# A change to a kernel

A Trainium2 kernel in raw Bass. Each change is traced through the code before it is run; then its result is given, and at the end why.

## The inputs

From the reference program:

~~~python
kernel_name = 'mk_rec_standalone_d1_rec_r8_748985'
_drawn_inputs = setup_inputs
def setup_inputs(seed: int=0):
    np.random.seed(seed)
    _w = jnp.asarray
    def _rec_inputs():
        import jax
        import jax.numpy as jnp
        _rk = jax.random.key(seed)
        r_movie_id = jax.random.randint(jax.random.fold_in(_rk, 1), (2048, 1), 145, 999883, jnp.int32)
        r_target_movie_id = jax.random.randint(jax.random.fold_in(_rk, 2), (2048, 1), 238, 999973, jnp.int32)
        return (r_movie_id, r_target_movie_id)
    r_movie_id, r_target_movie_id = _rec_inputs()
    def _L0_rec_setup():
        import jax, jax.numpy as jnp
        import numpy as np
        VOCAB = 125000
        EMBED = 64
        BATCH = 1024
        NUM_SAMPLED = 1024
        NEG_INF = -1000000000.0
        def _log_uniform_expected_count(ids, num_sampled, range_max):
            idsf = ids.astype(jnp.float32)
            p = (jnp.log(idsf + 2.0) - jnp.log(idsf + 1.0)) / jnp.log(float(range_max) + 1.0)
            return -jnp.expm1(num_sampled * jnp.log1p(-p))
        key = jax.random.key(seed)
        k1, k2, k3, k4, k5, k6 = jax.random.split(key, 6)
        movie_id = jax.random.randint(k1, (BATCH, 1), 0, VOCAB, dtype=jnp.int32)
        target_movie_id = jax.random.randint(k2, (BATCH, 1), 0, VOCAB, dtype=jnp.int32)
        sampled_ids = jax.random.randint(k3, (NUM_SAMPLED,), 0, VOCAB, dtype=jnp.int32)
        front_emb = jax.random.normal(k4, (VOCAB, EMBED), dtype=jnp.float32) * 0.05
        after_emb = jax.random.normal(k5, (VOCAB, EMBED), dtype=jnp.float32) * 0.05
        after_bias = jax.random.normal(k6, (VOCAB,), dtype=jnp.float32) * 0.05
        return {'movie_id': movie_id, 'target_movie_id': target_movie_id, 'sampled_ids': sampled_ids, 'front_emb': front_emb, 'after_emb': after_emb, 'after_bias': after_bias}
    _L0_rec_all = _L0_rec_setup()
    _L0_rec_in = {k: v for k, v in _L0_rec_all.items() if k in ('sampled_ids', 'front_emb', 'after_emb', 'after_bias')}
    del _L0_rec_all
    return {'r_movie_id': r_movie_id, 'r_target_movie_id': r_target_movie_id, 'L0_rec_sampled_ids': _L0_rec_in['sampled_ids'], 'L0_rec_front_emb': _L0_rec_in['front_emb'], 'L0_rec_after_emb': _L0_rec_in['after_emb'], 'L0_rec_after_bias': _L0_rec_in['after_bias']}
def setup_inputs(seed=0):
    import zlib
    import numpy as np
    out = dict(_drawn_inputs(seed))
    spreads = {}
    factors = {'L0_rec_front_emb': 8.0, 'L0_rec_after_emb': 8.0, 'L0_rec_after_bias': 7.005}
    for name, (base, spread) in spreads.items():
        noise = np.random.default_rng([zlib.crc32(name.encode()), seed]).standard_normal(out[name].shape)
        drawn = base * np.exp(spread * noise) if base else spread * noise
        out[name] = jnp.asarray(drawn.astype(out[name].dtype))
    for name, factor in factors.items():
        out[name] = (out[name] * factor).astype(out[name].dtype)
    return out
~~~

## The kernel

This version passes the check below.

~~~python
import math
import numpy as np
import concourse.bass as bass
from concourse import mybir
from concourse.alu_op_type import AluOpType as ALU
from contextlib import ExitStack
P = 128
VOCAB = 125000
EMBED = 64
AUG = EMBED + 1
SAMPLES = 1024
BATCH = 2048
SAMPLE_TILES = SAMPLES // P
TILES = BATCH // P
NEG_INF = -1e9
SLOTS = 4
PAIR = 2
QUARTERS = 4
GROUP = 4
BANK = 512
CORR = SAMPLE_TILES + TILES
SQRT_HALF = 0.70710677
LOG_P = (0.070376836, -0.1151461, 0.116769984)
LOG_Q = (-0.12420141, 0.14249323, -0.16668057)
LOG_R = (0.20000714, -0.24999994, 0.3333333)
LN2_LOW, LN2_HIGH = -0.00021219444, 0.6933594
def log_uniform_loss(nc, ids, sample_row, front, after, out):
    f32, i32 = mybir.dt.float32, mybir.dt.int32
    ACT = mybir.ActivationFunctionType
    AX = mybir.AxisListType
    ctx = ExitStack()
    with ctx:
        def sb(name, shape, dt=f32):
            return ctx.enter_context(nc.sbuf_tensor(name, shape, dt))
        def sem(name):
            return ctx.enter_context(nc.semaphore(name))
        LAB = SAMPLE_TILES
        MOV = SAMPLE_TILES + TILES
        COLS = MOV + TILES
        id_cols = sb("id_cols", [P, COLS], i32)
        wrap = sb("wrap", [P, COLS])
        wrapped = sb("wrapped", [P, COLS])
        rows = sb("rows", [P, COLS], i32)
        label = sb("label", [P, TILES])
        neg_label = sb("neg_label", [P, TILES])
        sample_ids = sb("sample_ids", [P, SAMPLES], i32)
        ident = sb("ident", [P, P])
        big = sb("big", [P, 1])
        ln_big = sb("ln_big", [P, 1])
        w_rows = sb("w_rows", [P, SAMPLE_TILES, AUG])
        x_rows = sb("x_rows", [P, TILES, AUG])
        t_rows = sb("t_rows", [P, TILES, AUG])
        f32r = mybir.dt.float32r
        w_high = sb("w_high", [P, SAMPLE_TILES, 2, EMBED], f32r)
        w_low = sb("w_low", [P, SAMPLE_TILES, 2, EMBED], f32r)
        wT_high = sb("wT_high", [P, SAMPLES], f32r)
        wT_low = sb("wT_low", [P, SAMPLES], f32r)
        x_split = sb("x_split", [P, 2, PAIR, 2, EMBED], f32r)
        xT = sb("xT", [P, 2, PAIR * P], f32r)
        b_cols = sb("b_cols", [P, SAMPLE_TILES])
        b_split = sb("b_split", [P, SAMPLE_TILES, 2], f32r)
        b_parts = sb("b_parts", [P, SAMPLES], f32r)
        ones = sb("ones", [P, P], f32r)
        masks = sb("masks", [P, TILES, SAMPLES])
        prod = sb("prod", [P, TILES, AUG])
        x12 = sb("x12", [P, 2 * CORR])
        expo = sb("expo", [P, 2 * CORR], i32)
        mant_i = sb("mant_i", [P, 2 * CORR], i32)
        small = sb("small", [P, 2 * CORR])
        expf = sb("expf", [P, 2 * CORR])
        mk = sb("mk", [P, 2 * CORR])
        r = sb("r", [P, 2 * CORR])
        r2 = sb("r2", [P, 2 * CORR])
        r3 = sb("r3", [P, 2 * CORR])
        pa = sb("pa", [P, 2 * CORR])
        pq = sb("pq", [P, 2 * CORR])
        pr = sb("pr", [P, 2 * CORR])
        half = sb("half", [P, 2 * CORR])
        logs = sb("logs", [P, 2 * CORR])
        diff = sb("diff", [P, CORR])
        tt = sb("tt", [P, CORR])
        ser = sb("ser", [P, CORR])
        et = sb("et", [P, CORR])
        quot = sb("quot", [P, CORR])
        sel = sb("sel", [P, CORR], i32)
        neg_id = sb("neg_id", [P, CORR])
        log_count = sb("log_count", [P, CORR])
        row_max = sb("row_max", [P, 2, TILES])
        sums = sb("sums", [P, TILES])
        dots = sb("dots", [P, TILES])
        top = sb("top", [P, TILES])
        shifted = sb("shifted", [P, 2, TILES])
        weights = sb("weights", [P, 2, TILES])
        total = sb("total", [P, TILES])
        log_total = sb("log_total", [P, TILES])
        loss = sb("loss", [P, TILES])
        logits = ctx.enter_context(nc.psum_tensor("logits", [P, SLOTS, SAMPLES], f32))
        ids_in = sem("ids_in")
        row_in = sem("row_in")
        rows_ok = sem("rows_ok")
        consts_ok = sem("consts_ok")
        ident_step = sem("ident_step")
        ident_ok = sem("ident_ok")
        labels_ok = sem("labels_ok")
        w_in = [sem(f"w_in{q}") for q in range(QUARTERS)]
        x_in = [sem(f"x_in{k}") for k in range(2)]
        t_in = [sem(f"t_in{k}") for k in range(GROUP)]
        step = sem("step")
        t_ready = sem("t_ready")
        et_ok = sem("et_ok")
        quot_ok = sem("quot_ok")
        log_count_ok = sem("log_count_ok")
        w_high_ok = sem("w_high_ok")
        w_low_ok = sem("w_low_ok")
        w_turned = sem("w_turned")
        wT_high_ok = sem("wT_high_ok")
        wT_low_ok = sem("wT_low_ok")
        b_split_ok = sem("b_split_ok")
        b_turned = sem("b_turned")
        b_parts_ok = sem("b_parts_ok")
        x_high_ok = sem("x_high_ok")
        x_low_ok = sem("x_low_ok")
        x_turned = sem("x_turned")
        xT_ok = sem("xT_ok")
        logits_ok = sem("logits_ok")
        act_mask = sem("act_mask")
        act_square = sem("act_square")
        dve_mask = sem("dve_mask")
        max_ok = sem("max_ok")
        exp_ok = sem("exp_ok")
        dot_ok = sem("dot_ok")
        shifted_ok = sem("shifted_ok")
        weights_ok = sem("weights_ok")
        total_ok = sem("total_ok")
        log_ok = sem("log_ok")
        loss_ok = sem("loss_ok")
        out_ok = sem("out_ok")
        on_act = lambda t: t % 2 == 0
        act_masks = [t for t in range(TILES) if on_act(t)]
        dve_masks = [t for t in range(TILES) if not on_act(t)]
        block = ctx.enter_context(nc.Block())
        @block.sync
        def _(sp):
            sp.dma_start(id_cols[:, :], ids).then_inc(ids_in, 16)
            sp.dma_start(sample_ids[:, :], sample_row.rearrange("(a n) -> a n", a=1).to_broadcast([P, SAMPLES])).then_inc(row_in, 16)
            sp.wait_ge(loss_ok, 1)
            sp.dma_start(out.rearrange("(p t) -> p t", t=TILES), loss[:, :]).then_inc(out_ok, 16)
            sp.wait_ge(out_ok, 16)
        @block.gpsimd
        def _(pool):
            pool.memset(ident[:, :], 0.0).then_inc(ident_step, 1)
            pool.memset(x_rows[:, :, EMBED], 1.0).then_inc(consts_ok, 1)
            pool.memset(ones[:, :].bitcast(f32), 1.0).then_inc(consts_ok, 1)
            pool.memset(b_parts[:, :].bitcast(f32), 0.0).then_inc(consts_ok, 1)
            pool.wait_ge(ident_step, 1)
            pool.affine_select(out=ident[:, :], in_=ident[:, :], compare_op=ALU.not_equal, fill=1.0,
                               base=0, pattern=[[-1, P]], channel_multiplier=1).then_inc(ident_ok, 1)
            def gather(dst, table, col):
                return pool.indirect_dma_start(dst, None, table,
                                               bass.IndirectOffsetOnAxis(ap=rows[:, col:col + 1], axis=0))
            def x_pair(u):
                if u >= 2:
                    pool.wait_ge(x_in[u % 2], 32 * (u // 2))
                for t in (2 * u, 2 * u + 1):
                    gather(x_rows[:, t, 0:EMBED], front, MOV + t).then_inc(x_in[u % 2], 16)
            def true_row(t):
                g, k = divmod(t, GROUP)
                if g:
                    pool.wait_ge(t_in[k], 16 * g)
                gather(t_rows[:, t, :], after, LAB + t).then_inc(t_in[k], 16)
            pool.wait_ge(rows_ok, 1)
            x_pair(0)
            for j in range(SAMPLE_TILES):
                gather(w_rows[:, j, :], after, j).then_inc(w_in[j // 2], 16)
            x_pair(1)
            for u in range(2, TILES // 2):
                x_pair(u)
                true_row(u - 2)
            for t in range(TILES // 2 - 2, TILES):
                true_row(t)
        @block.tensor
        def _(pe):
            pe.wait_ge(ident_ok, 1)
            pe.wait_ge(consts_ok, 3)
            def turn_x(u):
                pe.wait_ge(x_low_ok, u + 1)
                if u >= 2:
                    pe.wait_ge(exp_ok, 2 * u - 3)
                for i in range(PAIR):
                    m = nc.tensor.transpose(logits[:, 2 * u % SLOTS, i * P:(i + 1) * P],
                                            x_split[:, u % 2, i].rearrange("p a d -> p (a d)").bitcast(f32), ident[:, :])
                m.then_inc(x_turned, 1)
            turn_x(0)
            for q in range(QUARTERS):
                pe.wait_ge(w_low_ok, q + 1)
                if q == 0:
                    pe.wait_ge(xT_ok, 1)
                for part, src in enumerate((w_high, w_low)):
                    for i in range(2):
                        m = nc.tensor.transpose(logits[:, q, part * BANK + i * P:part * BANK + (i + 1) * P],
                                                src[:, 2 * q + i].rearrange("p a d -> p (a d)").bitcast(f32), ident[:, :])
                m.then_inc(w_turned, 1)
            pe.wait_ge(b_split_ok, 1)
            pe.wait_ge(wT_high_ok, 2)
            pe.wait_ge(wT_low_ok, 2)
            for j in range(SAMPLE_TILES):
                m = nc.tensor.transpose(logits[0:2, 1, j * P:(j + 1) * P], b_split[:, j, :].bitcast(f32), ident[:, :])
            m.then_inc(b_turned, 1)
            def score(t):
                for h in range(2):
                    bank = slice(h * BANK, (h + 1) * BANK)
                    o = logits[:, t % SLOTS, bank]
                    x = xT[:, t // 2 % 2, t % 2 * P:(t % 2 + 1) * P]
                    nc.tensor.matmul(o, x, wT_high[:, bank], start=True, stop=False)
                    nc.tensor.matmul(o, x, wT_low[:, bank], start=False, stop=False)
                    m = nc.tensor.matmul(o, ones[:, :], b_parts[:, bank], start=False, stop=True)
                m.then_inc(logits_ok, 1)
            pe.wait_ge(wT_high_ok, QUARTERS)
            pe.wait_ge(wT_low_ok, QUARTERS)
            pe.wait_ge(b_parts_ok, 2)
            for u in range(TILES // 2):
                pe.wait_ge(xT_ok, u + 1)
                score(2 * u)
                if u + 1 < TILES // 2:
                    turn_x(u + 1)
                if u >= 2:
                    pe.wait_ge(exp_ok, 2 * u - 2)
                score(2 * u + 1)
        @block.scalar
        def _(act):
            nc.scalar.preload_act_table_set("natural_log_exp_and_others")
            made = [0]
            def square(t):
                nc.scalar.activation(masks[:, t, :], sample_ids[:, :], ACT.Square,
                                     bias=neg_label[:, t:t + 1], scale=1.0).then_inc(act_square, 1)
            def hit(t):
                made[0] += 1
                act.wait_ge(act_square, made[0])
                nc.scalar.activation(masks[:, t, :], masks[:, t, :], ACT.Exp, bias=ln_big[:, 0:1],
                                     scale=-256.0).then_inc(act_mask, 1)
            act.wait_ge(row_in, 16)
            act.wait_ge(labels_ok, 1)
            def raise_w(q):
                act.wait_ge(w_in[q], 32)
                j = slice(2 * q, 2 * q + 2)
                nc.scalar.mul(w_high[:, j], w_rows[:, j, 0:EMBED].rearrange("p j (a d) -> p j a d", a=1)
                              .to_broadcast([P, 2, 2, EMBED]), -1.0).then_inc(w_high_ok, 1)
            def copy_w(q):
                act.wait_ge(w_turned, q + 1)
                c = slice(2 * q * P, (2 * q + 2) * P)
                nc.scalar.copy(wT_high[:, c], logits[:, q, 0:2 * P]).then_inc(wT_high_ok, 1)
            def raise_x(u):
                act.wait_ge(x_in[u % 2], 32 * (u // 2 + 1))
                if u >= 2:
                    act.wait_ge(x_turned, u - 1)
                nc.scalar.copy(x_split[:, u % 2, :, 0, :], x_rows[:, 2 * u:2 * u + 2, 0:EMBED]).then_inc(x_high_ok, 1)
            def copy_x(u):
                act.wait_ge(x_turned, u + 1)
                if u >= 2:
                    act.wait_ge(logits_ok, 2 * u - 2)
                nc.scalar.copy(xT[:, u % 2, :], logits[:, 2 * u % SLOTS, 0:PAIR * P]).then_inc(xT_ok, 1)
            square(0)
            hit(0)
            raise_x(0)
            raise_w(0)
            copy_x(0)
            square(2)
            copy_w(0)
            raise_w(1)
            act.wait_ge(t_ready, 1)
            nc.scalar.activation(et[:, :], tt[:, :], ACT.Exp, scale=-1.0).then_inc(et_ok, 1)
            hit(2)
            copy_w(1)
            square(4)
            raise_w(2)
            act.wait_ge(quot_ok, 1)
            nc.scalar.activation(log_count[:, :], quot[:, :], ACT.Ln).then_inc(log_count_ok, 1)
            hit(4)
            copy_w(2)
            square(6)
            raise_w(3)
            copy_w(3)
            todo = [8, 10, 12, 14]
            act.wait_ge(b_turned, 1)
            nc.scalar.copy(b_parts[0:2, 0:BANK], logits[0:2, 1, 0:BANK]).then_inc(b_parts_ok, 1)
            hit(6)
            for t in range(TILES):
                if t % 2 == 0 and t + 2 < TILES:
                    raise_x(t // 2 + 1)
                act.wait_ge(max_ok, t + 1)
                nc.scalar.activation(logits[:, t % SLOTS, :], logits[:, t % SLOTS, :], ACT.Exp, bias=row_max[:, 0, t:t + 1],
                                     scale=-1.0, accum_out=sums[:, t:t + 1]).then_inc(exp_ok, 1)
                if t % 2 == 0 and t + 2 < TILES:
                    copy_x(t // 2 + 1)
                if todo:
                    if t % 2 == 0:
                        square(todo[0])
                    else:
                        hit(todo.pop(0))
            act.wait_ge(shifted_ok, 1)
            nc.scalar.activation(weights[:, :, :], shifted[:, :, :], ACT.Exp).then_inc(weights_ok, 1)
            act.wait_ge(total_ok, 1)
            nc.scalar.activation(log_total[:, :], total[:, :], ACT.Ln).then_inc(log_ok, 1)
        @block.vector
        def _(dve):
            done = [0]
            V = nc.vector
            def link(ins):
                done[0] += 1
                ins.then_inc(step, 1)
                dve.wait_ge(step, done[0])
            todo = list(dve_masks)
            def make_mask():
                if todo:
                    t = todo.pop(0)
                    V.scalar_tensor_tensor(masks[:, t, :], sample_ids[:, :], label[:, t:t + 1],
                                           big[:, 0:1].to_broadcast([P, SAMPLES]), ALU.is_equal,
                                           ALU.mult).then_inc(dve_mask, 1)
            def lower_w(q):
                dve.wait_ge(w_high_ok, q + 1)
                for a in range(2):
                    j = slice(2 * q, 2 * q + 2)
                    m = V.scalar_tensor_tensor(w_low[:, j, a], w_rows[:, j, 0:EMBED], -1.0, w_high[:, j, a].bitcast(f32),
                                               ALU.mult, ALU.subtract)
                m.then_inc(w_low_ok, 1)
            def copy_w(q):
                dve.wait_ge(w_turned, q + 1)
                c = slice(2 * q * P, (2 * q + 2) * P)
                V.tensor_copy(wT_low[:, c], logits[:, q, BANK:BANK + 2 * P]).then_inc(wT_low_ok, 1)
            def lower_x(u):
                dve.wait_ge(x_high_ok, u + 1)
                V.tensor_tensor(x_split[:, u % 2, :, 1, :], x_rows[:, 2 * u:2 * u + 2, 0:EMBED],
                                x_split[:, u % 2, :, 0, :].bitcast(f32), ALU.subtract).then_inc(x_low_ok, 1)
            dve.wait_ge(ids_in, 16)
            link(V.tensor_scalar(wrap[:, :], id_cols[:, :], 0.0, float(VOCAB), ALU.is_lt, ALU.mult))
            link(V.scalar_tensor_tensor(wrapped[:, :], id_cols[:, :], float(VOCAB - 1), wrap[:, :], ALU.min, ALU.add))
            V.tensor_scalar(rows[:, :], wrapped[:, :], 0.0, None, ALU.max).then_inc(rows_ok, 1)
            V.memset(big[:, :], -NEG_INF)
            V.memset(ln_big[:, :], math.log(-NEG_INF))
            V.tensor_scalar(label[:, :], id_cols[:, LAB:MOV], 1.0, None, ALU.mult)
            link(V.tensor_scalar(neg_label[:, :], id_cols[:, LAB:MOV], -1.0, None, ALU.mult))
            V.tensor_scalar(neg_id[:, :], id_cols[:, 0:CORR], 0.0, 3e38, ALU.min, ALU.mult).then_inc(labels_ok, 1)
            V.tensor_scalar(x12[:, 0:CORR], id_cols[:, 0:CORR], 1.0, None, ALU.add)
            link(V.tensor_scalar(x12[:, CORR:], id_cols[:, 0:CORR], 2.0, None, ALU.add))
            bits = x12[:, :].bitcast(i32)
            V.tensor_scalar(expo[:, :], bits, 23, None, ALU.logical_shift_right)
            link(V.tensor_scalar(mant_i[:, :], bits, 0x7fffff, 0x3f000000, ALU.bitwise_and, ALU.bitwise_or))
            m = mant_i[:, :].bitcast(f32)
            V.tensor_scalar(small[:, :], m, SQRT_HALF, None, ALU.is_lt)
            link(V.scalar_tensor_tensor(mk[:, :], m, SQRT_HALF, m, ALU.is_lt, ALU.mult))
            V.scalar_tensor_tensor(expf[:, :], expo[:, :], 126.0, small[:, :], ALU.subtract, ALU.subtract)
            link(V.scalar_tensor_tensor(r[:, :], m, 1.0, mk[:, :], ALU.subtract, ALU.add))
            V.tensor_scalar(pa[:, :], r[:, :], LOG_P[0], LOG_P[1], ALU.mult, ALU.add)
            V.tensor_scalar(pq[:, :], r[:, :], LOG_Q[0], LOG_Q[1], ALU.mult, ALU.add)
            V.tensor_scalar(pr[:, :], r[:, :], LOG_R[0], LOG_R[1], ALU.mult, ALU.add)
            link(V.tensor_tensor(r2[:, :], r[:, :], r[:, :], ALU.mult))
            V.tensor_tensor(pa[:, :], pa[:, :], r[:, :], ALU.mult)
            V.tensor_tensor(pq[:, :], pq[:, :], r[:, :], ALU.mult)
            V.tensor_tensor(pr[:, :], pr[:, :], r[:, :], ALU.mult)
            V.scalar_tensor_tensor(half[:, :], r2[:, :], -0.5, r[:, :], ALU.mult, ALU.add)
            link(V.tensor_tensor(r3[:, :], r2[:, :], r[:, :], ALU.mult))
            link(V.scalar_tensor_tensor(pa[:, :], pa[:, :], LOG_P[2], r3[:, :], ALU.add, ALU.mult))
            link(V.scalar_tensor_tensor(pa[:, :], pq[:, :], LOG_Q[2], pa[:, :], ALU.add, ALU.add))
            link(V.tensor_tensor(pa[:, :], pa[:, :], r3[:, :], ALU.mult))
            link(V.scalar_tensor_tensor(pa[:, :], pr[:, :], LOG_R[2], pa[:, :], ALU.add, ALU.add))
            link(V.tensor_tensor(pa[:, :], pa[:, :], r3[:, :], ALU.mult))
            link(V.scalar_tensor_tensor(pa[:, :], expf[:, :], LN2_LOW, pa[:, :], ALU.mult, ALU.add))
            link(V.tensor_tensor(half[:, :], half[:, :], pa[:, :], ALU.add))
            link(V.scalar_tensor_tensor(logs[:, :], expf[:, :], LN2_HIGH, half[:, :], ALU.mult, ALU.add))
            link(V.tensor_tensor(diff[:, :], logs[:, CORR:], logs[:, 0:CORR], ALU.subtract))
            lower_x(0)
            lower_w(0)
            log_range = math.log(VOCAB + 1.0)
            c = [SAMPLES / (n * log_range ** n) for n in range(1, 7)]
            link(V.tensor_scalar(tt[:, :], diff[:, :], c[5], c[4], ALU.mult, ALU.add))
            link(V.tensor_tensor(tt[:, :], tt[:, :], diff[:, :], ALU.mult))
            for n in (3, 2, 1):
                link(V.scalar_tensor_tensor(tt[:, :], tt[:, :], c[n], diff[:, :], ALU.add, ALU.mult))
            link(V.scalar_tensor_tensor(tt[:, :], tt[:, :], c[0], diff[:, :], ALU.add, ALU.mult))
            copy_w(0)
            lower_w(1)
            e = [(-1.0) ** n / math.factorial(n + 1) for n in range(8)]
            V.tensor_scalar(sel[:, :], tt[:, :], 0.5, None, ALU.is_lt).then_inc(t_ready, 1)
            link(V.tensor_scalar(ser[:, :], tt[:, :], e[7], e[6], ALU.mult, ALU.add))
            link(V.tensor_tensor(ser[:, :], ser[:, :], tt[:, :], ALU.mult))
            for n in (5, 4, 3, 2, 1, 0):
                link(V.scalar_tensor_tensor(ser[:, :], ser[:, :], e[n], tt[:, :], ALU.add, ALU.mult))
            copy_w(1)
            lower_w(2)
            dve.wait_ge(et_ok, 1)
            link(V.tensor_scalar(quot[:, :], et[:, :], -1.0, 1.0, ALU.mult, ALU.add))
            link(V.copy_predicated(quot[:, :], sel[:, :], ser[:, :]))
            V.tensor_tensor(quot[:, :], quot[:, :], neg_id[:, :], ALU.add).then_inc(quot_ok, 1)
            copy_w(2)
            dve.wait_ge(row_in, 16)
            make_mask()
            lower_w(3)
            dve.wait_ge(log_count_ok, 1)
            dve.wait_ge(w_in[3], 32)
            link(V.tensor_tensor(b_cols[:, :], log_count[:, 0:SAMPLE_TILES], w_rows[:, :, EMBED], ALU.subtract))
            link(V.tensor_copy(b_split[:, :, 0], b_cols[:, :]))
            V.tensor_tensor(b_split[:, :, 1], b_cols[:, :], b_split[:, :, 0].bitcast(f32), ALU.subtract).then_inc(b_split_ok, 1)
            copy_w(3)
            dve.wait_ge(b_turned, 1)
            V.tensor_copy(b_parts[0:2, BANK:], logits[0:2, 1, BANK:]).then_inc(b_parts_ok, 1)
            make_mask()
            make_mask()
            def top_logit(t):
                dve.wait_ge(logits_ok, t + 1)
                if on_act(t):
                    dve.wait_ge(act_mask, act_masks.index(t) + 1)
                else:
                    dve.wait_ge(dve_mask, dve_masks.index(t) + 1)
                V.tensor_tensor_reduce(out=logits[:, t % SLOTS, :], in0=logits[:, t % SLOTS, :], in1=masks[:, t, :],
                                       scale=1.0, scalar=3e38, op0=ALU.add, op1=ALU.min,
                                       accum_out=row_max[:, 0, t:t + 1]).then_inc(max_ok, 1)
            def dot(t):
                g, k = divmod(t, GROUP)
                dve.wait_ge(x_in[t // 2 % 2], 32 * (t // 4 + 1))
                dve.wait_ge(t_in[k], 16 * (g + 1))
                V.tensor_tensor_reduce(out=prod[:, t, :], in0=x_rows[:, t, :], in1=t_rows[:, t, :],
                                       scale=1.0, scalar=0.0, op0=ALU.mult, op1=ALU.add,
                                       accum_out=dots[:, t:t + 1]).then_inc(dot_ok, 1)
            dots_at = {3: 1, 5: 1, 7: 1, 9: 1, 11: 2, 12: 2, 13: 3, 14: 2, 15: 3}
            dots_done = 0
            dve.wait_ge(consts_ok, 3)
            for t in range(TILES):
                top_logit(t)
                if t % 2 == 0 and t + 2 < TILES:
                    lower_x(t // 2 + 1)
                if t % 2 == 0:
                    make_mask()
                for _ in range(dots_at.get(t, 0)):
                    dot(dots_done)
                    dots_done += 1
            dve.wait_ge(dot_ok, TILES)
            link(V.tensor_tensor(row_max[:, 1, :], log_count[:, SAMPLE_TILES:], dots[:, :], ALU.subtract))
            link(V.tensor_tensor(top[:, :], row_max[:, 0, :], row_max[:, 1, :], ALU.min))
            V.tensor_tensor(shifted[:, 0, :], top[:, :], row_max[:, 0, :], ALU.subtract)
            V.tensor_tensor(shifted[:, 1, :], top[:, :], row_max[:, 1, :], ALU.subtract).then_inc(shifted_ok, 1)
            dve.wait_ge(weights_ok, 1)
            dve.wait_ge(exp_ok, TILES)
            link(V.tensor_tensor(total[:, :], sums[:, :], weights[:, 0, :], ALU.mult))
            V.tensor_tensor(total[:, :], total[:, :], weights[:, 1, :], ALU.add).then_inc(total_ok, 1)
            dve.wait_ge(log_ok, 1)
            V.tensor_tensor(loss[:, :], log_total[:, :], shifted[:, 1, :], ALU.subtract).then_inc(loss_ok, 1)
def kernel(**inputs):
    import concourse.bacc as bacc
    from concourse.bass_utils import run_bass_kernel_spmd as run
    nc = bacc.Bacc("TRN2", target_bir_lowering=False, num_devices=1)
    got = {k: np.asarray(v) for k, v in inputs.items()}
    sampled = got["L0_rec_sampled_ids"]
    arrays = {
        "ids": np.concatenate([sampled.reshape(SAMPLE_TILES, P).T, got["r_target_movie_id"].reshape(P, TILES),
                               got["r_movie_id"].reshape(P, TILES)], axis=1),
        "sample_row": sampled,
        "front": got["L0_rec_front_emb"],
        "after": np.concatenate([got["L0_rec_after_emb"], got["L0_rec_after_bias"].reshape(VOCAB, 1)], axis=1),
    }
    arrays = {k: np.ascontiguousarray(a) for k, a in arrays.items()}
    args = [nc.dram_tensor(k, a.shape, mybir.dt.from_np(a.dtype), kind="ExternalInput").ap()
            for k, a in arrays.items()]
    out = nc.dram_tensor("out", (BATCH,), mybir.dt.float32, kind="ExternalOutput").ap()
    log_uniform_loss(nc, *args, out)
    return run(nc, [arrays], core_ids=[0]).results[0]["out"]
~~~

## The check

Each version is built for the chip and then run in the instruction-level simulator with its race detector on. The run must end, and the outputs must be finite and agree with the reference within bounds. A version can fail by a data race, a semaphore race, a deadlock, NaN or inf, wrong values, a read of memory that it has not written, or a refusal by the build. The simulator fills memory that was never written with NaN and refuses most reads of bytes that still belong to an earlier tile.

## Change 1, to the kernel above

~~~diff
--- before.py
+++ after.py
@@ -13,8 +13,9 @@
 SAMPLE_TILES = SAMPLES // P
 TILES = BATCH // P
 NEG_INF = -1e9
-SLOTS = 4
+SLOTS = 3
 PAIR = 2
+WARM_UP = 6
 QUARTERS = 4
 GROUP = 4
 BANK = 512
@@ -94,7 +95,11 @@
         total = sb("total", [P, TILES])
         log_total = sb("log_total", [P, TILES])
         loss = sb("loss", [P, TILES])
-        logits = ctx.enter_context(nc.psum_tensor("logits", [P, SLOTS, SAMPLES], f32))
+        psum = ctx.enter_context(nc.psum_tensor("psum", [P, 8, BANK], f32))
+        def logits(t):
+            return psum[:, 2 * (t % SLOTS):2 * (t % SLOTS) + 2, :].rearrange("p a n -> p (a n)")
+        def x_bank(u):
+            return 2 * SLOTS + u % 2
         ids_in = sem("ids_in")
         row_in = sem("row_in")
         rows_ok = sem("rows_ok")
@@ -172,11 +177,9 @@
             x_pair(0)
             for j in range(SAMPLE_TILES):
                 gather(w_rows[:, j, :], after, j).then_inc(w_in[j // 2], 16)
-            x_pair(1)
-            for u in range(2, TILES // 2):
+            for u in range(1, TILES // 2):
                 x_pair(u)
-                true_row(u - 2)
-            for t in range(TILES // 2 - 2, TILES):
+            for t in range(TILES):
                 true_row(t)
         @block.tensor
         def _(pe):
@@ -185,47 +188,59 @@
             def turn_x(u):
                 pe.wait_ge(x_low_ok, u + 1)
                 if u >= 2:
-                    pe.wait_ge(exp_ok, 2 * u - 3)
+                    pe.wait_ge(xT_ok, u - 1)
                 for i in range(PAIR):
-                    m = nc.tensor.transpose(logits[:, 2 * u % SLOTS, i * P:(i + 1) * P],
+                    m = nc.tensor.transpose(psum[:, x_bank(u), i * P:(i + 1) * P],
                                             x_split[:, u % 2, i].rearrange("p a d -> p (a d)").bitcast(f32), ident[:, :])
                 m.then_inc(x_turned, 1)
-            turn_x(0)
-            for q in range(QUARTERS):
+            def turn_w(q):
                 pe.wait_ge(w_low_ok, q + 1)
-                if q == 0:
-                    pe.wait_ge(xT_ok, 1)
                 for part, src in enumerate((w_high, w_low)):
                     for i in range(2):
-                        m = nc.tensor.transpose(logits[:, q, part * BANK + i * P:part * BANK + (i + 1) * P],
+                        m = nc.tensor.transpose(psum[:, 2 * q + part, i * P:(i + 1) * P],
                                                 src[:, 2 * q + i].rearrange("p a d -> p (a d)").bitcast(f32), ident[:, :])
                 m.then_inc(w_turned, 1)
-            pe.wait_ge(b_split_ok, 1)
+            def turn_b(q):
+                pe.wait_ge(b_split_ok, 1 if q < 3 else 2)
+                pe.wait_ge(wT_high_ok, q + 1)
+                for i in range(2):
+                    m = nc.tensor.transpose(psum[0:2, 2 * q, (2 + i) * P:(3 + i) * P],
+                                            b_split[:, 2 * q + i, :].bitcast(f32), ident[:, :])
+                m.then_inc(b_turned, 1)
+            turn_x(0)
+            for q in range(QUARTERS - 1):
+                turn_w(q)
+            pe.wait_ge(xT_ok, 1)
+            for q in range(QUARTERS - 1):
+                turn_b(q)
+            pe.wait_ge(wT_low_ok, 1)
             pe.wait_ge(wT_high_ok, 2)
-            pe.wait_ge(wT_low_ok, 2)
-            for j in range(SAMPLE_TILES):
-                m = nc.tensor.transpose(logits[0:2, 1, j * P:(j + 1) * P], b_split[:, j, :].bitcast(f32), ident[:, :])
-            m.then_inc(b_turned, 1)
+            for _ in range(WARM_UP):
+                nc.tensor.matmul(psum[:, 1, :], wT_high[:, 0:P], wT_high[:, 0:BANK], start=True, stop=True)
+            turn_w(3)
+            turn_b(3)
             def score(t):
+                if t >= SLOTS:
+                    pe.wait_ge(exp_ok, t - SLOTS + 1)
                 for h in range(2):
-                    bank = slice(h * BANK, (h + 1) * BANK)
-                    o = logits[:, t % SLOTS, bank]
+                    part = slice(h * BANK, (h + 1) * BANK)
+                    o = psum[:, 2 * (t % SLOTS) + h, :]
                     x = xT[:, t // 2 % 2, t % 2 * P:(t % 2 + 1) * P]
-                    nc.tensor.matmul(o, x, wT_high[:, bank], start=True, stop=False)
-                    nc.tensor.matmul(o, x, wT_low[:, bank], start=False, stop=False)
-                    m = nc.tensor.matmul(o, ones[:, :], b_parts[:, bank], start=False, stop=True)
+                    nc.tensor.matmul(o, x, wT_high[:, part], start=True, stop=False)
+                    nc.tensor.matmul(o, x, wT_low[:, part], start=False, stop=False)
+                    m = nc.tensor.matmul(o, ones[:, :], b_parts[:, part], start=False, stop=True)
                 m.then_inc(logits_ok, 1)
             pe.wait_ge(wT_high_ok, QUARTERS)
             pe.wait_ge(wT_low_ok, QUARTERS)
-            pe.wait_ge(b_parts_ok, 2)
+            pe.wait_ge(b_parts_ok, QUARTERS)
             for u in range(TILES // 2):
                 pe.wait_ge(xT_ok, u + 1)
                 score(2 * u)
-                if u + 1 < TILES // 2:
-                    turn_x(u + 1)
-                if u >= 2:
-                    pe.wait_ge(exp_ok, 2 * u - 2)
+                if u == 0:
+                    turn_x(1)
                 score(2 * u + 1)
+                if u + 2 < TILES // 2:
+                    turn_x(u + 2)
         @block.scalar
         def _(act):
             nc.scalar.preload_act_table_set("natural_log_exp_and_others")
@@ -243,60 +258,70 @@
             def raise_w(q):
                 act.wait_ge(w_in[q], 32)
                 j = slice(2 * q, 2 * q + 2)
-                nc.scalar.mul(w_high[:, j], w_rows[:, j, 0:EMBED].rearrange("p j (a d) -> p j a d", a=1)
-                              .to_broadcast([P, 2, 2, EMBED]), -1.0).then_inc(w_high_ok, 1)
+                nc.scalar.copy(w_high[:, j], w_rows[:, j, 0:EMBED].rearrange("p j (a d) -> p j a d", a=1)
+                               .to_broadcast([P, 2, 2, EMBED])).then_inc(w_high_ok, 1)
             def copy_w(q):
                 act.wait_ge(w_turned, q + 1)
                 c = slice(2 * q * P, (2 * q + 2) * P)
-                nc.scalar.copy(wT_high[:, c], logits[:, q, 0:2 * P]).then_inc(wT_high_ok, 1)
+                nc.scalar.copy(wT_high[:, c], psum[:, 2 * q, 0:2 * P]).then_inc(wT_high_ok, 1)
+            def copy_b(q):
+                act.wait_ge(b_turned, q + 1)
+                c = slice(2 * q * P, (2 * q + 2) * P)
+                nc.scalar.copy(b_parts[0:2, c], psum[0:2, 2 * q, 2 * P:4 * P]).then_inc(b_parts_ok, 1)
             def raise_x(u):
                 act.wait_ge(x_in[u % 2], 32 * (u // 2 + 1))
                 if u >= 2:
                     act.wait_ge(x_turned, u - 1)
-                nc.scalar.copy(x_split[:, u % 2, :, 0, :], x_rows[:, 2 * u:2 * u + 2, 0:EMBED]).then_inc(x_high_ok, 1)
+                nc.scalar.mul(x_split[:, u % 2, :, 0, :], x_rows[:, 2 * u:2 * u + 2, 0:EMBED], -1.0).then_inc(x_high_ok, 1)
             def copy_x(u):
                 act.wait_ge(x_turned, u + 1)
                 if u >= 2:
                     act.wait_ge(logits_ok, 2 * u - 2)
-                nc.scalar.copy(xT[:, u % 2, :], logits[:, 2 * u % SLOTS, 0:PAIR * P]).then_inc(xT_ok, 1)
+                nc.scalar.copy(xT[:, u % 2, :], psum[:, x_bank(u), 0:PAIR * P]).then_inc(xT_ok, 1)
             square(0)
             hit(0)
             raise_x(0)
+            square(2)
+            hit(2)
             raise_w(0)
             copy_x(0)
-            square(2)
-            copy_w(0)
-            raise_w(1)
+            square(4)
             act.wait_ge(t_ready, 1)
             nc.scalar.activation(et[:, :], tt[:, :], ACT.Exp, scale=-1.0).then_inc(et_ok, 1)
-            hit(2)
-            copy_w(1)
-            square(4)
-            raise_w(2)
+            raise_w(1)
             act.wait_ge(quot_ok, 1)
             nc.scalar.activation(log_count[:, :], quot[:, :], ACT.Ln).then_inc(log_count_ok, 1)
             hit(4)
+            raise_w(2)
+            copy_w(0)
+            copy_w(1)
             copy_w(2)
-            square(6)
+            act.wait_ge(consts_ok, 3)
+            copy_b(0)
+            copy_b(1)
+            copy_b(2)
             raise_w(3)
             copy_w(3)
+            copy_b(3)
+            raise_x(1)
+            square(6)
+            hit(6)
             todo = [8, 10, 12, 14]
-            act.wait_ge(b_turned, 1)
-            nc.scalar.copy(b_parts[0:2, 0:BANK], logits[0:2, 1, 0:BANK]).then_inc(b_parts_ok, 1)
-            hit(6)
-            for t in range(TILES):
-                if t % 2 == 0 and t + 2 < TILES:
-                    raise_x(t // 2 + 1)
+            def exps(t):
                 act.wait_ge(max_ok, t + 1)
-                nc.scalar.activation(logits[:, t % SLOTS, :], logits[:, t % SLOTS, :], ACT.Exp, bias=row_max[:, 0, t:t + 1],
-                                     scale=-1.0, accum_out=sums[:, t:t + 1]).then_inc(exp_ok, 1)
-                if t % 2 == 0 and t + 2 < TILES:
-                    copy_x(t // 2 + 1)
+                nc.scalar.activation(logits(t), logits(t), ACT.Exp, bias=row_max[:, 0, t:t + 1], scale=-1.0,
+                                     accum_out=sums[:, t:t + 1]).then_inc(exp_ok, 1)
+            for u in range(TILES // 2):
+                exps(2 * u)
+                if u + 1 < TILES // 2:
+                    copy_x(u + 1)
+                if u + 2 < TILES // 2:
+                    raise_x(u + 2)
                 if todo:
-                    if t % 2 == 0:
-                        square(todo[0])
-                    else:
-                        hit(todo.pop(0))
+                    square(todo[0])
+                exps(2 * u + 1)
+                if todo:
+                    hit(todo.pop(0))
             act.wait_ge(shifted_ok, 1)
             nc.scalar.activation(weights[:, :, :], shifted[:, :, :], ACT.Exp).then_inc(weights_ok, 1)
             act.wait_ge(total_ok, 1)
@@ -318,19 +343,18 @@
                                            ALU.mult).then_inc(dve_mask, 1)
             def lower_w(q):
                 dve.wait_ge(w_high_ok, q + 1)
-                for a in range(2):
-                    j = slice(2 * q, 2 * q + 2)
-                    m = V.scalar_tensor_tensor(w_low[:, j, a], w_rows[:, j, 0:EMBED], -1.0, w_high[:, j, a].bitcast(f32),
-                                               ALU.mult, ALU.subtract)
-                m.then_inc(w_low_ok, 1)
+                j = slice(2 * q, 2 * q + 2)
+                V.tensor_tensor(w_low[:, j], w_rows[:, j, 0:EMBED].rearrange("p j (a d) -> p j a d", a=1)
+                                .to_broadcast([P, 2, 2, EMBED]), w_high[:, j].bitcast(f32),
+                                ALU.subtract).then_inc(w_low_ok, 1)
             def copy_w(q):
                 dve.wait_ge(w_turned, q + 1)
                 c = slice(2 * q * P, (2 * q + 2) * P)
-                V.tensor_copy(wT_low[:, c], logits[:, q, BANK:BANK + 2 * P]).then_inc(wT_low_ok, 1)
+                V.tensor_copy(wT_low[:, c], psum[:, 2 * q + 1, 0:2 * P]).then_inc(wT_low_ok, 1)
             def lower_x(u):
                 dve.wait_ge(x_high_ok, u + 1)
-                V.tensor_tensor(x_split[:, u % 2, :, 1, :], x_rows[:, 2 * u:2 * u + 2, 0:EMBED],
-                                x_split[:, u % 2, :, 0, :].bitcast(f32), ALU.subtract).then_inc(x_low_ok, 1)
+                V.scalar_tensor_tensor(x_split[:, u % 2, :, 1, :], x_rows[:, 2 * u:2 * u + 2, 0:EMBED], -1.0,
+                                       x_split[:, u % 2, :, 0, :].bitcast(f32), ALU.mult, ALU.subtract).then_inc(x_low_ok, 1)
             dve.wait_ge(ids_in, 16)
             link(V.tensor_scalar(wrap[:, :], id_cols[:, :], 0.0, float(VOCAB), ALU.is_lt, ALU.mult))
             link(V.scalar_tensor_tensor(wrapped[:, :], id_cols[:, :], float(VOCAB - 1), wrap[:, :], ALU.min, ALU.add))
@@ -369,7 +393,6 @@
             link(V.scalar_tensor_tensor(logs[:, :], expf[:, :], LN2_HIGH, half[:, :], ALU.mult, ALU.add))
             link(V.tensor_tensor(diff[:, :], logs[:, CORR:], logs[:, 0:CORR], ALU.subtract))
             lower_x(0)
-            lower_w(0)
             log_range = math.log(VOCAB + 1.0)
             c = [SAMPLES / (n * log_range ** n) for n in range(1, 7)]
             link(V.tensor_scalar(tt[:, :], diff[:, :], c[5], c[4], ALU.mult, ALU.add))
@@ -377,33 +400,37 @@
             for n in (3, 2, 1):
                 link(V.scalar_tensor_tensor(tt[:, :], tt[:, :], c[n], diff[:, :], ALU.add, ALU.mult))
             link(V.scalar_tensor_tensor(tt[:, :], tt[:, :], c[0], diff[:, :], ALU.add, ALU.mult))
-            copy_w(0)
-            lower_w(1)
             e = [(-1.0) ** n / math.factorial(n + 1) for n in range(8)]
             V.tensor_scalar(sel[:, :], tt[:, :], 0.5, None, ALU.is_lt).then_inc(t_ready, 1)
             link(V.tensor_scalar(ser[:, :], tt[:, :], e[7], e[6], ALU.mult, ALU.add))
             link(V.tensor_tensor(ser[:, :], ser[:, :], tt[:, :], ALU.mult))
             for n in (5, 4, 3, 2, 1, 0):
                 link(V.scalar_tensor_tensor(ser[:, :], ser[:, :], e[n], tt[:, :], ALU.add, ALU.mult))
-            copy_w(1)
-            lower_w(2)
             dve.wait_ge(et_ok, 1)
             link(V.tensor_scalar(quot[:, :], et[:, :], -1.0, 1.0, ALU.mult, ALU.add))
             link(V.copy_predicated(quot[:, :], sel[:, :], ser[:, :]))
             V.tensor_tensor(quot[:, :], quot[:, :], neg_id[:, :], ALU.add).then_inc(quot_ok, 1)
+            lower_w(0)
+            lower_w(1)
+            def split_b(j0, j1):
+                j = slice(j0, j1)
+                link(V.tensor_tensor(b_cols[:, j], log_count[:, j], w_rows[:, j, EMBED], ALU.subtract))
+                link(V.tensor_copy(b_split[:, j, 0], b_cols[:, j]))
+                V.tensor_tensor(b_split[:, j, 1], b_cols[:, j], b_split[:, j, 0].bitcast(f32), ALU.subtract).then_inc(b_split_ok, 1)
+            lower_w(2)
+            dve.wait_ge(log_count_ok, 1)
+            for q in range(3):
+                dve.wait_ge(w_in[q], 32)
+            split_b(0, 6)
+            copy_w(0)
+            copy_w(1)
             copy_w(2)
+            dve.wait_ge(w_in[3], 32)
+            split_b(6, 8)
+            lower_w(3)
+            copy_w(3)
+            lower_x(1)
             dve.wait_ge(row_in, 16)
-            make_mask()
-            lower_w(3)
-            dve.wait_ge(log_count_ok, 1)
-            dve.wait_ge(w_in[3], 32)
-            link(V.tensor_tensor(b_cols[:, :], log_count[:, 0:SAMPLE_TILES], w_rows[:, :, EMBED], ALU.subtract))
-            link(V.tensor_copy(b_split[:, :, 0], b_cols[:, :]))
-            V.tensor_tensor(b_split[:, :, 1], b_cols[:, :], b_split[:, :, 0].bitcast(f32), ALU.subtract).then_inc(b_split_ok, 1)
-            copy_w(3)
-            dve.wait_ge(b_turned, 1)
-            V.tensor_copy(b_parts[0:2, BANK:], logits[0:2, 1, BANK:]).then_inc(b_parts_ok, 1)
-            make_mask()
             make_mask()
             def top_logit(t):
                 dve.wait_ge(logits_ok, t + 1)
@@ -411,7 +438,7 @@
                     dve.wait_ge(act_mask, act_masks.index(t) + 1)
                 else:
                     dve.wait_ge(dve_mask, dve_masks.index(t) + 1)
-                V.tensor_tensor_reduce(out=logits[:, t % SLOTS, :], in0=logits[:, t % SLOTS, :], in1=masks[:, t, :],
+                V.tensor_tensor_reduce(out=logits(t), in0=logits(t), in1=masks[:, t, :],
                                        scale=1.0, scalar=3e38, op0=ALU.add, op1=ALU.min,
                                        accum_out=row_max[:, 0, t:t + 1]).then_inc(max_ok, 1)
             def dot(t):
@@ -421,13 +448,13 @@
                 V.tensor_tensor_reduce(out=prod[:, t, :], in0=x_rows[:, t, :], in1=t_rows[:, t, :],
                                        scale=1.0, scalar=0.0, op0=ALU.mult, op1=ALU.add,
                                        accum_out=dots[:, t:t + 1]).then_inc(dot_ok, 1)
-            dots_at = {3: 1, 5: 1, 7: 1, 9: 1, 11: 2, 12: 2, 13: 3, 14: 2, 15: 3}
+            dots_at = {8: 1, 9: 2, 10: 2, 11: 2, 12: 2, 13: 2, 14: 2, 15: 3}
             dots_done = 0
             dve.wait_ge(consts_ok, 3)
             for t in range(TILES):
                 top_logit(t)
-                if t % 2 == 0 and t + 2 < TILES:
-                    lower_x(t // 2 + 1)
+                if t % 2 and t // 2 + 2 < TILES // 2:
+                    lower_x(t // 2 + 2)
                 if t % 2 == 0:
                     make_mask()
                 for _ in range(dots_at.get(t, 0)):
~~~

### Trace

1. Hunks in order.
- Constants: `SLOTS` 4 to 3, `WARM_UP = 6` added.
- PSUM: `logits [P, 4, 1024]` becomes `psum [P, 8, 512]`, still 8 banks. `logits(t)` is banks 2(t%3) and 2(t%3)+1; `x_bank(u)` is 6 or 7.
- Pool: all x pairs now come before all `true_row` calls (`x_in`, `t_in`).
- PE: `turn_x` waits on `xT_ok`; `turn_w` and `turn_b` become functions; warm-up matmuls go to bank 1; `score` waits on `exp_ok`; the main loop is reordered.
- ACT: w is copied and x is negated; `copy_b` is new; setup and loop are reordered.
- DVE: `lower_w` is one 4-D `tensor_tensor`, `lower_x` a `scalar_tensor_tensor`; `split_b` runs in two parts; one mask before the loop; `lower_x` at odd t; `dots_at` changed.

2. Pool. `for u in range(1, TILES // 2)` issues pairs 1 to 7. Pair 2 waits `x_in[0]` >= 32, pair 3 waits `x_in[1]` >= 32, and pair 7 waits `x_in[1]` >= 96. Can a later DMA fill an earlier count? The Trainium skill's DMA page warns of that for shared semaphores, but each pair waits for the full earlier total, and readers wait for 32*(u//2+1), both gathers complete. `t_in[k]` is guarded by `16 * g` in the same way. Closed.

3. Early PSUM use. `turn_x(0)` writes bank 6. `turn_w(0..2)` write banks 0 to 5, all unused before. `turn_w(3)` writes banks 6 and 7; does it hit ACT's read in `copy_x(0)`? `pe.wait_ge(xT_ok, 1)` stands before the first `turn_b`, so that read is over.

4. `turn_b(q)` writes bank 2q, columns 256 to 511, partitions 0 to 1. ACT reads the same bank in `copy_w(q)`. By the skill's PSUM page a collision is by bank and quadrant, so disjoint columns give no cover; `pe.wait_ge(wT_high_ok, q + 1)` gives it. DVE's `copy_w(q)` reads bank 2q+1, another bank. While PE is at `turn_b(1)` on bank 2, ACT may read bank 0 in `copy_b(0)` or bank 4 in `copy_w(2)`. No overlap. `turn_b(3)` writes bank 6 after `wT_high_ok` >= 4.

5. Warm-up: output bank 1, inputs `wT_high[:, 0:P]` and `wT_high[:, 0:BANK]`. Columns 0 to 511 come from `copy_w(0)` and `copy_w(1)`: `wT_high_ok` >= 2 covers them. DVE's read of bank 1 is `copy_w(0)`, covered by `wT_low_ok` >= 1. ACT's possible `copy_w(2)` writes columns 512 to 767, disjoint. Output is 512 fp32, one bank. `score(0)` h=1 later opens bank 1 with `start=True`, so the leftovers are overwritten in PE order.

6. Setup order for a cycle. ACT: `raise_x(0)`, squares and hits, `raise_w(0)`, `copy_x(0)` (needs `turn_x(0)`, fed by `lower_x(0)`, which DVE runs before the tt chain), then `t_ready`, `et`, `raise_w(1)`, `quot_ok`, Ln. DVE gives `t_ready`, waits `et_ok`, gives `quot_ok`, and only then waits for w_high. ACT goes on to `raise_w(2)`; DVE `lower_w(0..2)` and `split_b(0, 6)` follow. PE runs `turn_w(0..2)` once `w_low_ok` is 3. ACT copies 0 to 2, which need `w_turned` 3. PE `turn_b(0..2)` need `b_split_ok` 1 and `wT_high_ok` 3.

7. Fourth quarter. ACT `copy_b(0..2)` need `b_turned` 3, met; then `raise_w(3)`. DVE, after `copy_w(2)`, runs `split_b(6, 8)` and `lower_w(3)` on `w_high_ok` 4. PE `turn_w(3)` on `w_low_ok` 4. ACT `copy_w(3)`, PE `turn_b(3)` on `b_split_ok` 2, ACT `copy_b(3)`, `raise_x(1)`, DVE `lower_x(1)`. No wait points back.

8. Bias bytes. `split_b(0, 6)` fills columns 0 to 5, which `turn_b(0..2)` read; the second fills 6 and 7, disjoint from what PE may be reading. Both `b_cols` and high-part dependencies go through `link`. The `w_rows[:, j, EMBED]` reads are covered by `w_in[0..2]`, then `w_in[3]`. `b_parts` rows 0 to 1 get 4 pieces of 256 columns, after `act.wait_ge(consts_ok, 3)`; the other rows hold the memset zeros. PE waits `b_parts_ok` >= 4.

9. Entering the scores: `wT_high_ok`, `wT_low_ok` and `b_parts_ok` all reach 4, so every setup read of banks 0 to 7 has ended. Trip u=0: `score(0)`, `turn_x(1)` into bank 7 (DVE's bank 7 read was `copy_w(3)`, covered), `score(1)`, then `turn_x(2)` into bank 6 with `xT_ok` >= 1.

10. Can `turn_x(2)` stall the loop? It needs `x_low_ok` 3: DVE `lower_x(2)` after `top_logit(1)`, which needs `logits_ok` 2, issued earlier on PE. It also needs `raise_x(2)`, after `exps(0)` and `copy_x(1)`; the latter needs `x_turned` 2, issued between the scores. `raise_x(2)` needs `x_turned` >= 1. Fine.

11. Middle trip u=2: `xT_ok` 3 from `copy_x(2)` in ACT trip 1 (`x_turned` 3, `logits_ok` 2). `score(4)` waits `exp_ok` 2, `score(5)` waits 3, met by `exps(2)`. `turn_x(4)` waits `lower_x(4)` at t=5 and `raise_x(4)` after `exps(4)`; DVE reaches t=5 from `score(5)`. Last: `turn_x(7)` at u=5, `lower_x(7)` at t=11, `raise_x(7)` in ACT trip 5, `copy_x(7)` in trip 6. `score(15)` waits `exp_ok` 13. No cycle.

12. Reuse. `score(t)` takes slot t%3 after `exp_ok` >= t-2, which is `exps(t-3)`, the last reader. `turn_x(u)` waits `xT_ok` >= u-1, which is `copy_x(u-2)`, the last reader of that bank. `copy_x(u)` overwrites `xT` after `logits_ok` >= 2u-2, scores through 2u-3, exactly pair u-2. `raise_x(u)` waits `x_turned` >= u-1, and `turn_x(u-2)` itself followed `lower_x(u-2)`. Closed.

13. Masks. DVE makes mask 1 before the loop, then 3 at t=0, 5 at t=2, up to 15 at t=12; each precedes its use. ACT makes 0, 2, 4, 6 beforehand; hit(8) follows `exps(1)`, hit(14) follows `exps(7)`. `made` runs 1 to 8 in step with the squares. Dots: 1+2+2+2+2+2+2+3 = 16, matching `dve.wait_ge(dot_ok, TILES)`.

14. Values. Before: x times -w. Now high = -x rounded, low = (x * -1) - high, and w high plus w low sum to w; the product is still -x·w. The bias part stays log_count minus bias. The duplicated w halves still meet x high and x low.

15. Operands. New `lower_w` has three free dims, [65,2],[0,2],[1,64], with no immediate. The skill's DVE page gives `s3s3d3_tt` three 3-D patterns without immediates, so the form fits if partition is counted apart, as the SBUF page's separate active-channel count implies. `lower_x` with an immediate has only two free dims, like the former `lower_w`. `logits(t)` joins two adjacent banks contiguously. Each PSUM-reading DVE op has one PSUM input; `top_logit`'s mask is in SBUF.

16. Weighing. No race, cycle or wrong value was found. The riskiest new access is the warm-up write into bank 1, closed by `pe.wait_ge(wT_low_ok, 1)`; next is the b transposes sharing ACT's bank, closed by `pe.wait_ge(wT_high_ok, q + 1)`. The residual risk is the builder's view of the 4-D operand. The forecast is a pass.

Verdict before the run: it passes the check (chance of passing: 88 in 100).

### Result

The version passed the check.

## Why change 1 passed

A near version failed with a data race:

~~~text
RaceCondition: Single-core race (core 0)
READ(b_parts) without proper synchronization with prior op WRITE(b_parts) which is Activation instruction #17, but this READ is only synchronized with Activation instructions through #16.
Prior Instruction I-440 : ACT TensorCopy wait:S[b_turned]>=1 out=[dt.float32r@b_parts_set:[[1024, 2], [1, 256]]] in=[dt.float32@psum_set+256:[[4096, 2], [1, 256]]]  update:S[b_parts_ok]++1
[cut]
~~~

From that version to this one:

~~~diff
--- before.py
+++ after.py
@@ -215,6 +215,7 @@
                 turn_b(q)
             pe.wait_ge(wT_low_ok, 1)
+            pe.wait_ge(wT_high_ok, 2)
             for _ in range(WARM_UP):
-                nc.tensor.matmul(psum[:, 1, :], ones[:, :], b_parts[:, 0:BANK], start=True, stop=True)
+                nc.tensor.matmul(psum[:, 1, :], wT_high[:, 0:P], wT_high[:, 0:BANK], start=True, stop=True)
             turn_w(3)
             turn_b(3)
~~~

The easiest place to break is the warm-up matmuls, which issue in the middle of ACT's setup copies. They read `wT_high[:, 0:BANK]`, filled by ACT's `copy_w(0)` and `copy_w(1)`. `pe.wait_ge(wT_high_ok, 2)` covers both. `turn_b(2)` has already met `pe.wait_ge(wT_high_ok, q + 1)` with value 3, so the added line restates an order that PE already had. What mattered was the change of operand.

The near version read `b_parts[:, 0:BANK]`. The message names ACT instruction #17, waiting `b_turned` >= 1 and writing 256 columns on 2 partitions: `copy_b(0)`. Counting ACT's compute instructions from `square(0)` puts `copy_w(2)` at #16 and `copy_b(0)` at #17. PE's wait for `wT_high_ok` 3 reaches #16, exactly as the message says. Nothing before the warm-up waits on `b_parts_ok`; that wait, `pe.wait_ge(b_parts_ok, QUARTERS)`, comes later and protects the scores, not the warm-up.

The deciding rule, from the message, is that a read must be synchronized with the engine's prior write. Bank 1 is free as output: DVE's `copy_w(0)` is its reader and `pe.wait_ge(wT_low_ok, 1)` orders it. `score(0)` then overwrites the bank with `start=True`.

On a chip. No chip run of this version is shown, and a pass in the simulator leaves that open.

The trace in hindsight. The forecast was right. Step 5 decided it, by naming the writers of each warm-up operand and the waits for them. One phrase there is false: "ACT's possible `copy_w(2)` writes columns 512 to 767". It cannot still be pending, because `turn_b(2)` comes before the warm-up and waits `wT_high_ok` >= 3; ACT may instead be in `copy_b`. The verdict is unaffected. Step 6's "once `w_low_ok` is 3" is false for the first two calls: `turn_w(0)` needs 1 and `turn_w(1)` needs 2. The `w_turned` 3 and `wT_high_ok` 3 there, and `b_turned` 3 in step 7, are likewise what the last call of each group needs. Step 12 calls `copy_x(u-2)` the last reader of the bank for every `turn_x(u)`. That is false for `turn_x(2)`: ACT's `copy_w(3)` and `copy_b(3)` read bank 6 after `copy_x(0)`, and PE's waits for `wT_high_ok` and `b_parts_ok` before the score loop cover them, as step 9 has it. The other counts hold on recount: `x_in` 96, `exp_ok` 13 for `score(15)`, 8 masks per engine, 16 dots. The result settles step 16's doubt over the builder accepting the 4-D `lower_w` operand.

To carry over. When filler matmuls are placed among setup copies, check each operand's last writer against the waits PE has already passed, even if the product is discarded; a wait for the initial memset does not cover a later partial write.
